# Ordering and pacing of the indirect row sends into the expert table on the GpSimd queue

A Trainium2 kernel in raw Bass, reviewed for correctness before it was run.

## The reference

~~~python
import numpy as np
import jax
import jax.numpy as jnp
def _softmax(x, axis=-1):
    return jax.nn.softmax(x, axis=axis)
def _gelu(x):
    return jax.nn.gelu(x, approximate=True)
def _silu(x):
    return jax.nn.silu(x)
def _sigmoid(x):
    return jax.nn.sigmoid(x)
def _layernorm(x, axis=-1, eps=1e-05):
    m = jnp.mean(x, axis=axis, keepdims=True)
    v = jnp.var(x, axis=axis, keepdims=True)
    return (x - m) / jnp.sqrt(v + eps)
def _scatter_add(tgt, idx, src, axis=0):
    return tgt.at[idx].add(src)
def _segment_sum(src, seg, n):
    return jax.ops.segment_sum(src, seg, n)
kernel_name = 'mk_flamingo_gated_d2_seqx_r8_934323'
def setup_inputs(seed: int=0):
    np.random.seed(seed)
    _w = jnp.asarray
    def _rec_inputs():
        import jax
        import jax.numpy as jnp
        _rk = jax.random.key(seed)
        x = 4.136e-05 + 0.9999 * jax.random.normal(jax.random.fold_in(_rk, 1), (4, 512, 128), jnp.float32)
        _lenS = 512 - jax.random.randint(jax.random.fold_in(_rk, 7), (4,), 0, max(1, 512 // 4) + 1, jnp.int32)
        _lenS2 = 77 - jax.random.randint(jax.random.fold_in(_rk, 8), (4,), 0, max(1, 77 // 4) + 1, jnp.int32)
        _ctx_1024P = jax.random.normal(jax.random.fold_in(_rk, 11), (4, 16, 128), jnp.float32)
        _ctx_1024c = jax.random.dirichlet(jax.random.fold_in(_rk, 511), 0.3 * jnp.ones((16,), jnp.float32), (4, 77))
        _ctx_1024t = jnp.einsum('bsk,bkd->bsd', _ctx_1024c, _ctx_1024P)
        _ctx_1024t = _ctx_1024t * jax.lax.rsqrt(jnp.mean(jnp.square(_ctx_1024t)) + 1e-12) * 0.953939
        ctx_1024 = -0.000125008 + 0.999885 * (_ctx_1024t + 0.3 * jax.random.normal(jax.random.fold_in(_rk, 611), (4, 77, 128), jnp.float32))
        _validS = jnp.arange(512)[None, :] < _lenS[:, None]
        _validS2 = jnp.arange(77)[None, :] < _lenS2[:, None]
        _causal = jnp.tril(jnp.ones((512, 512), dtype=bool))
        mask_1x1xSxS2_bk1 = jnp.broadcast_to(_validS2[0:1, None, None, :], (1, 1, 512, 77))
        _g = jax.random.normal(jax.random.fold_in(_rk, 9001), (2, 2), jnp.float32)
        _g = jnp.sign(_g) * jnp.maximum(jnp.abs(_g), 1.0) + (_g == 0) * 1.0
        g_xattn = _g[0]
        g_ffn = _g[1]
        return (x, ctx_1024, mask_1x1xSxS2_bk1, g_xattn, g_ffn)
    x, ctx_1024, mask_1x1xSxS2_bk1, g_xattn, g_ffn = _rec_inputs()
    def _L0_xattn_setup():
        import jax, jax.numpy as jnp
        import numpy as np
        B, TB, TH, D = (32, 128, 32, 128)
        key = jax.random.key(seed)
        kb, kh, kw = jax.random.split(key, 3)
        b = jax.random.normal(kb, (B, TB, D), dtype=jnp.float32)
        h = jax.random.normal(kh, (B, TH, D), dtype=jnp.float32)
        W_b = jax.random.normal(kw, (1, D, D), dtype=jnp.float32) * (1.0 / np.sqrt(D))
        return {'b': b, 'h': h, 'W_b': W_b}
    _L0_xattn_all = _L0_xattn_setup()
    _L0_xattn_in = {k: v for k, v in _L0_xattn_all.items() if k in ('W_b',)}
    del _L0_xattn_all
    def _L0_ffn_setup():
        import jax, jax.numpy as jnp
        import numpy as np
        QMAX = 127.0
        def _ste_round(v):
            return v + jax.lax.stop_gradient(jnp.round(v) - v)
        def _act_fake_quant(x, clip_factor):
            scale = jax.nn.sigmoid(clip_factor) * jnp.max(jnp.abs(x)) / QMAX
            return jnp.clip(_ste_round(x / scale), -QMAX - 1.0, QMAX) * scale
        def _weight_fake_quant(w):
            scale = jnp.max(jnp.abs(w), axis=1, keepdims=True) / QMAX
            return jnp.clip(_ste_round(w / scale), -QMAX - 1.0, QMAX) * scale
        key = jax.random.key(seed)
        k1, k2, k3, k4 = jax.random.split(key, 4)
        B, S, H, I = (8, 1024, 128, 352)
        return {'x': jax.random.normal(k1, (B, S, H), dtype=jnp.float32), 'clip_x': jnp.full((1,), 4.0, dtype=jnp.float32), 'clip_down': jnp.full((1,), 4.0, dtype=jnp.float32), 'w_gate': jax.random.normal(k2, (I, H), dtype=jnp.float32) * 0.02, 'w_up': jax.random.normal(k3, (I, H), dtype=jnp.float32) * 0.02, 'w_down': jax.random.normal(k4, (H, I), dtype=jnp.float32) * 0.02}
    _L0_ffn_all = _L0_ffn_setup()
    _L0_ffn_in = {k: v for k, v in _L0_ffn_all.items() if k in ('clip_x', 'clip_down', 'w_gate', 'w_up', 'w_down')}
    del _L0_ffn_all
    def _L1_xattn_setup():
        import jax, jax.numpy as jnp
        import numpy as np
        D_MODEL = 128
        NUM_HEADS = 16
        D_K = D_MODEL // NUM_HEADS
        def _split(x):
            B, S, _ = x.shape
            return x.reshape(B, S, NUM_HEADS, D_K).transpose(0, 2, 1, 3)
        key = jax.random.key(seed)
        ks = jax.random.split(key, 8)
        B, S = (2, 256)
        query = jax.random.normal(ks[0], (B, S, D_MODEL), dtype=jnp.float32)
        k_in = jax.random.normal(ks[1], (B, S, D_MODEL), dtype=jnp.float32)
        value = jax.random.normal(ks[2], (B, S, D_MODEL), dtype=jnp.float32)
        mask = jnp.triu(jnp.ones((S, S), dtype=bool), k=1)[None, None, :, :]
        scale = 1.0 / np.sqrt(D_MODEL)
        W_q = jax.random.normal(ks[3], (D_MODEL, D_MODEL), dtype=jnp.float32) * scale
        W_k = jax.random.normal(ks[4], (D_MODEL, D_MODEL), dtype=jnp.float32) * scale
        W_v = jax.random.normal(ks[5], (D_MODEL, D_MODEL), dtype=jnp.float32) * scale
        W_o = jax.random.normal(ks[6], (D_MODEL, D_MODEL), dtype=jnp.float32) * scale
        return {'query': query, 'key': k_in, 'value': value, 'mask': mask, 'W_q': W_q, 'W_k': W_k, 'W_v': W_v, 'W_o': W_o}
    _L1_xattn_all = _L1_xattn_setup()
    _L1_xattn_in = {k: v for k, v in _L1_xattn_all.items() if k in ('W_q', 'W_k', 'W_v', 'W_o')}
    del _L1_xattn_all
    def _L1_ffn_setup():
        import jax, jax.numpy as jnp
        import numpy as np
        TOP_K = 2
        key = jax.random.key(seed)
        k1, k2, k3, k4 = jax.random.split(key, 4)
        B, S, H, F, E = (2, 256, 128, 352, 8)
        hidden_states = jax.random.normal(k1, (B, S, H), dtype=jnp.float32)
        wqkv = jax.random.normal(k2, (3 * E, H), dtype=jnp.float32) * 0.02
        w1 = jax.random.normal(k3, (E, 2 * F, H), dtype=jnp.float32) * 0.02
        w2 = jax.random.normal(k4, (E, H, F), dtype=jnp.float32) * 0.02
        return {'hidden_states': hidden_states, 'wqkv': wqkv, 'w1': w1, 'w2': w2}
    _L1_ffn_all = _L1_ffn_setup()
    _L1_ffn_in = {k: v for k, v in _L1_ffn_all.items() if k in ('wqkv', 'w1', 'w2')}
    del _L1_ffn_all
    return {'x': x, 'ctx_1024': ctx_1024, 'mask_1x1xSxS2_bk1': mask_1x1xSxS2_bk1, 'g_xattn': g_xattn, 'g_ffn': g_ffn, 'L0_xattn_W_b': _L0_xattn_in['W_b'], 'L0_ffn_clip_x': _L0_ffn_in['clip_x'], 'L0_ffn_clip_down': _L0_ffn_in['clip_down'], 'L0_ffn_w_gate': _L0_ffn_in['w_gate'], 'L0_ffn_w_up': _L0_ffn_in['w_up'], 'L0_ffn_w_down': _L0_ffn_in['w_down'], 'L1_xattn_W_q': _L1_xattn_in['W_q'], 'L1_xattn_W_k': _L1_xattn_in['W_k'], 'L1_xattn_W_v': _L1_xattn_in['W_v'], 'L1_xattn_W_o': _L1_xattn_in['W_o'], 'L1_ffn_wqkv': _L1_ffn_in['wqkv'], 'L1_ffn_w1': _L1_ffn_in['w1'], 'L1_ffn_w2': _L1_ffn_in['w2']}
def reference(x, ctx_1024, mask_1x1xSxS2_bk1, g_xattn, g_ffn, L0_xattn_W_b, L0_ffn_clip_x, L0_ffn_clip_down, L0_ffn_w_gate, L0_ffn_w_up, L0_ffn_w_down, L1_xattn_W_q, L1_xattn_W_k, L1_xattn_W_v, L1_xattn_W_o, L1_ffn_wqkv, L1_ffn_w1, L1_ffn_w2):
    import jax
    import jax.numpy as jnp
    def _L0_xattn_ref(b, h, W_b):
        import jax, jax.numpy as jnp
        import numpy as np
        B, TB, TH, D = (32, 128, 32, 128)
        W = W_b[0]
        hW = jnp.einsum('bqd,de->bqe', h, W)
        scores = jnp.einsum('bqe,bke->bqk', hW, b)
        attn = jax.nn.softmax(scores, axis=-1)
        ctx = jnp.einsum('bqk,bkd->bqd', attn, b)
        return ctx
    def _L0_ffn_ref(x, clip_x, clip_down, w_gate, w_up, w_down):
        import jax, jax.numpy as jnp
        import numpy as np
        QMAX = 127.0
        def _ste_round(v):
            return v + jax.lax.stop_gradient(jnp.round(v) - v)
        def _act_fake_quant(x, clip_factor):
            scale = jax.nn.sigmoid(clip_factor) * jnp.max(jnp.abs(x)) / QMAX
            return jnp.clip(_ste_round(x / scale), -QMAX - 1.0, QMAX) * scale
        def _weight_fake_quant(w):
            scale = jnp.max(jnp.abs(w), axis=1, keepdims=True) / QMAX
            return jnp.clip(_ste_round(w / scale), -QMAX - 1.0, QMAX) * scale
        xq = _act_fake_quant(x, clip_x[0])
        gate = jnp.einsum('bsh,ih->bsi', xq, _weight_fake_quant(w_gate))
        up = jnp.einsum('bsh,ih->bsi', xq, _weight_fake_quant(w_up))
        h = _act_fake_quant(jax.nn.silu(gate) * up, clip_down[0])
        return jnp.einsum('bsi,hi->bsh', h, _weight_fake_quant(w_down))
    def _L1_xattn_ref(query, key, value, mask, W_q, W_k, W_v, W_o):
        import jax, jax.numpy as jnp
        import numpy as np
        D_MODEL = 128
        NUM_HEADS = 16
        D_K = D_MODEL // NUM_HEADS
        def _split(x):
            B, S, _ = x.shape
            return x.reshape(B, S, NUM_HEADS, D_K).transpose(0, 2, 1, 3)
        Q = _split(query @ W_q.T)
        K = _split(key @ W_k.T)
        V = _split(value @ W_v.T)
        scores = jnp.einsum('bhqd,bhkd->bhqk', Q, K) / jnp.sqrt(jnp.float32(D_K))
        scores = jnp.where(mask, -jnp.inf, scores)
        attn_w = jax.nn.softmax(scores, axis=-1)
        attn_w = jnp.nan_to_num(attn_w, nan=0.0)
        out = jnp.einsum('bhqk,bhkd->bhqd', attn_w, V)
        B, _, Sq, _ = out.shape
        merged = out.transpose(0, 2, 1, 3).reshape(B, Sq, D_MODEL)
        return merged @ W_o.T
    def _L1_ffn_ref(hidden_states, wqkv, w1, w2):
        import jax, jax.numpy as jnp
        import numpy as np
        TOP_K = 2
        b, s, h = hidden_states.shape
        E = w1.shape[0]
        mixed = hidden_states @ wqkv.T
        q, k, v = jnp.split(mixed, 3, axis=-1)
        q = q.astype(jnp.float32)
        k = k.astype(jnp.float32)
        v = v.astype(jnp.float32)
        attn = jax.nn.softmax(q[..., :, None] * k[..., None, :], axis=-1)
        logits = jnp.einsum('bsej,bsj->bse', attn, v).reshape(-1, E)
        top_logits, idx = jax.lax.top_k(logits, TOP_K)
        scores = jax.nn.softmax(top_logits.astype(jnp.float32), axis=-1).astype(hidden_states.dtype)
        N = b * s
        x = hidden_states.reshape(N, h)
        token_ids = jnp.repeat(jnp.arange(N), TOP_K)
        expert_ids = idx.reshape(-1)
        x_rep = x[token_ids]
        out = jnp.zeros_like(x_rep)
        for e in range(E):
            h1 = x_rep @ w1[e].T
            a, g = jnp.split(h1, 2, axis=-1)
            he = jax.nn.silu(a) * g @ w2[e].T
            out = out + jnp.where((expert_ids == e)[:, None], he, jnp.zeros((), out.dtype))
        out = out * scores.reshape(-1, 1)
        combined = out.reshape(N, TOP_K, h).sum(axis=1)
        return combined.reshape(b, s, h)
    x = x + jnp.tanh(g_xattn[0]) * _L0_xattn_ref(ctx_1024, _layernorm(x, axis=-1), L0_xattn_W_b)
    x = x + jnp.tanh(g_ffn[0]) * _L0_ffn_ref(_layernorm(x, axis=-1), L0_ffn_clip_x, L0_ffn_clip_down, L0_ffn_w_gate, L0_ffn_w_up, L0_ffn_w_down)
    x = x + jnp.tanh(g_xattn[1]) * _L1_xattn_ref(_layernorm(x, axis=-1), ctx_1024, ctx_1024, mask_1x1xSxS2_bk1, L1_xattn_W_q, L1_xattn_W_k, L1_xattn_W_v, L1_xattn_W_o)
    x = x + jnp.tanh(g_ffn[1]) * _L1_ffn_ref(_layernorm(x, axis=-1), L1_ffn_wqkv, L1_ffn_w1, L1_ffn_w2)
    return x
_drawn_inputs = setup_inputs
def setup_inputs(seed=0):
    import zlib
    import numpy as np
    out = dict(_drawn_inputs(seed))
    spreads = {'g_ffn': (-1.0, 0.6)}
    factors = {'L0_ffn_w_gate': 8.0,
     'L0_ffn_w_up': 8.0,
     'L0_ffn_w_down': 8.0,
     'L1_ffn_wqkv': 8.0,
     'L1_ffn_w1': 8.0,
     'L1_ffn_w2': 8.0}
    for name, (base, spread) in spreads.items():
        noise = np.random.default_rng([zlib.crc32(name.encode()), seed]).standard_normal(out[name].shape)
        drawn = base * np.exp(spread * noise) if base else spread * noise
        out[name] = jnp.asarray(drawn.astype(out[name].dtype))
    for name, factor in factors.items():
        out[name] = (out[name] * factor).astype(out[name].dtype)
    return out
~~~

## The kernel before

This version passed the check below.

Parts that the change does not touch are left out, as marked.

~~~python
from contextlib import ExitStack
import numpy as np
import concourse.bass as bass
from concourse import mybir
F32, BF16, I8, I32, U32, U8 = (mybir.dt.float32, mybir.dt.bfloat16, mybir.dt.int8, mybir.dt.int32,
                               mybir.dt.uint32, mybir.dt.uint8)
ALU = mybir.AluOpType
ACT = mybir.ActivationFunctionType
AX = mybir.AxisListType
P = 128
EPS = 1e-5
QMAX = 127.0
BIG = 1e30
FLOOR = -1e29
TINY = 1e-30
RSQRT_SEED = float(0x5F3759DF)
def flamingo_kernel(nc, x, ctx_rows, ctxT, mask, scal, wbT, w_gate, w_up, w_down,
                    wqT, wkT, wvT, woT, wqkvT, w1T, w2T, out):
    NB, S, D = x.shape
    KS = ctx_rows.shape[1]
    TB = S // P
    NT = NB * TB
    F = w_gate.shape[0]
    FC = [(c * P, min(P, F - c * P)) for c in range((F + P - 1) // P)]
    NF = len(FC)
    E = w1T.shape[0]
    H, DH = 16, 8
    HG = 32 // DH
    GC = HG * KS
    NG = H // HG
    HK = H * KS
    THIRD = (GC + 2) // 3
    HCH = [(g * GC + t * THIRD, min(THIRD, GC - t * THIRD)) for t in range(3) for g in range(NG)]
    HEADS = [(c0 // KS, (c0 + n - 1) // KS) for c0, n in HCH]
    NCH = len(HCH)
    HU = H // 2 * KS
    TOK = NB * S
    TILES_E = TOK // P
    NULL = E * TILES_E
    NTILE = (2 * TOK + E * (P - 1)) // P
    ROW = D + 16
    RING = 8
    XRING = 18
    SENT = (2, 4)
    WARM = 6
    FULL = [-((E * (P - 1) - 2 * S * (b + 1)) // P) for b in (1, 2)]
    PHASES = [(0, FULL[0]), (FULL[0], FULL[1]), (FULL[1], NTILE)]
    NPART = 3
    KM = NPART * H
    KROWS = KM + KS
    HS = S // 2
    TR = NCH // NG
    NOWHERE = 2 * TOK
    tbl = nc.dram_tensor("expert_rows", ((NULL + 1) * P, ROW), F32, kind="Internal").ap()
    planes = nc.dram_tensor("expert_out", (2 * TOK, D), F32, kind="Internal").ap()
    ctx = ExitStack()
    with ctx:
        def sb(name, shape, dt=F32):
            return ctx.enter_context(nc.sbuf_tensor(name, shape, dt))
        def sem(name):
            return ctx.enter_context(nc.semaphore(name))
        duo = ctx.enter_context(nc.psum_tensor("duo", [P, 2, 512], F32))
        bank = [ctx.enter_context(nc.psum_tensor(f"bank{i}", [P, 512], F32)) for i in range(2)] + [duo[:, 0, :], duo[:, 1, :]]
        wide = ctx.enter_context(nc.psum_tensor("wide", [P, 4, 512], F32))
# ... lines 65 to 93 left out
        NH = NB * NF * S
# ... lines 95 to 115 left out
        LAP = NF * P - F
# ... lines 117 to 127 left out
        slot = sb("slot", [P, 2, NT], I32)
        blank = sb("blank", [P, 3, ROW])
        cntf = sb("cntf", [1, E]); cnti = sb("cnti", [1, E], I32); tls = sb("tls", [1, E]); tend = sb("tend", [1, E])
        begin = sb("begin", [1, E + 1]); taken = sb("taken", [1, E]); upto = sb("upto", [1, E + 1]); gain = sb("gain", [1, E])
# ... lines 132 to 158 left out
            sem(n) for n in ("am_ready", "amT_psum", "amr_ready", "amb_psum", "qscale_ready"))
        h8_ready, hb_ready, gu_psum, sil_ready, hid_ready = (
            sem(n) for n in ("h8_ready", "hb_ready", "gu_psum", "sil_ready", "hid_ready"))
        hid8_ready, hidb_ready, dn_psum, dn_ready = sem("hid8_ready"), sem("hidb_ready"), sem("dn_psum"), sem("dn_ready")
        q_psum, q_ready = sem("q_psum"), sem("q_ready")
        sC_psum, max_ready, split_ready, comb_psum, combT_ready, mneg_copied, pick_made = (
            sem(n) for n in ("sC_psum", "max_ready", "split_ready", "comb_psum", "combT_ready", "mneg_copied", "pick_made"))
        sT_psum, pT_ready, pv_psum, e_gate = sem("sT_psum"), sem("pT_ready"), sem("pv_psum"), sem("e_gate")
        ln_ready, rE_ready, oT_ready, wo_psum, xC_ready = (
            sem(n) for n in ("ln_ready", "rE_ready", "oT_ready", "wo_psum", "xC_ready"))
        mix_psum, qkm_ready, qke_ready, gd_ready, ge_ready, ohs_ready, rank_psum, slot_ready = (
            sem(n) for n in ("mix_psum", "qkm_ready", "qke_ready", "gd_ready", "ge_ready", "ohs_ready", "rank_psum", "slot_ready"))
        pay2_ready, mix_read, rank_read = sem("pay2_ready"), sem("mix_read"), sem("rank_read")
        blank_ready, tbl_blank, rows_sent = sem("blank_ready"), sem("tbl_blank"), [sem("rows_sent0"), sem("rows_sent1")]
        turns_ready = sem("turns_ready")
        e_load = [sem(f"e_load{i}") for i in range(XRING)]
        e_scat = [sem(f"e_scat{i}") for i in range(XRING)]
        e_hT_psum, e_hT, e_w1, e_sil, e_hid, e_w2, e_y = (
            sem(n) for n in ("e_hT_psum", "e_hT", "e_w1", "e_sil", "e_hid", "e_w2", "e_y"))
        lap_zero = sem("lap_zero")
        w1_load = [sem(f"w1_load{i}") for i in range(RING)]
        y_load = [sem("y_load0"), sem("y_load1")]
        out_ready, out_sent = sem("out_ready"), sem("out_sent")
        x_v = x.rearrange("b (p j) d -> b p j d", p=P)
        out_v = out.rearrange("b (p j) d -> b p j d", p=P)
        pl_v = planes.rearrange("(k b p j) d -> k b p j d", k=2, b=NB, p=P)
        tbl_v = tbl.rearrange("(p n r) c -> p n (r c)", p=P, r=3)
        quads = [("max", 0, j) for j in range(TB)]
        for b in range(NB):
            for t in range(TR):
                quads.append(("exp", b, t))
                if b + 1 < NB and t < 2:
                    quads += [("max", b + 1, 2 * t), ("max", b + 1, 2 * t + 1)]
        quad_no = {q: n for n, q in enumerate(quads)}
        pairs = [wide[:, 0:2, :], wide[:, 2:4, :], duo[:]]
        def pair(kind, b, k, i):
            return pairs[(2 * quad_no[kind, b, k] + i) % 3]
        def emptied(place):
            kind, b, k = quads[place // 2]
            if kind == "max":
                return max_ready, 2 * (TB * b + k) + place % 2 + 1
            return pT_ready, NG * (TR * b + k) + 2 * (place % 2 + 1)
        def obank(b, half):
            return bank[2] if b == NB - 1 and half else bank[1][:]
        def sbank(b):
            return wide[:, 3, :] if b % 2 else bank[1][:]
        rsqrt_turns = [NB + b for b in range(NB - 1)] + list(range(2 * NB, 3 * NB + 2)) + [4 * NB - 1]
        def keys(t):
            return slice(THIRD * t, THIRD * t + HCH[NG * t][1])
        def xb(b):
            return xs[:, b * TB:(b + 1) * TB, :]
        block = ctx.enter_context(nc.Block())
        @block.sync
        def _(sp):
            for b in range(NB):
                sp.dma_start(xb(b), x_v[b]).then_inc(ld_x[b], 16)
            for w, k in ((w_gate, 0), (w_up, NF)):
                sp.dma_start(wgu[:, k:k + 2, :], w[0:2 * P, :].rearrange("(c p) d -> p c d", p=P)).then_inc(ld_wb, 16)
                sp.dma_start(wgu[0:FC[-1][1], k + 2, :], w[2 * P:F, :]).then_inc(ld_wb, 16)
            sp.dma_start(wd[:], w_down).then_inc(ld_wb, 16)
            for t, w in ((wqT_s, wqT), (wkT_s, wkT), (wvT_s, wvT), (woT_s, woT), (wqkv_s, wqkvT)):
                sp.dma_start(t[:], w).then_inc(ld_wc, 16)
            sp.dma_start(msk[:], mask.rearrange("(p j) k -> p j k", p=P)).then_inc(ld_wc, 16)
            sp.wait_ge(va_ready, 1)
            sp.wait_ge(vblk_zero, 1)
            for c, (c0, n) in enumerate(HCH):
                for hd in range(HEADS[c][0], HEADS[c][1] + 1):
                    a, z = max(c0, hd * KS), min(c0 + n, (hd + 1) * KS)
                    l = hd % HG
                    sp.dma_start(vblk[a - c0:z - c0, c, :, l * DH:(l + 1) * DH],
                                 va[a - hd * KS:z - hd * KS, :, hd * DH:(hd + 1) * DH]).then_inc(vblk_ready, 16)
            w2v = w2_s[:].rearrange("p (e c d) -> p e c d", e=E, c=NF)
            for c, (f0, n) in enumerate(FC):
                sp.dma_start(w2v[P - n:P, :, c, :], w2T[:, f0:f0 + n, :].rearrange("e f d -> f e d")).then_inc(ld_exp, 16)
            def numbers(of, i, n, most):
                _, vs = nc.values_load_multi_w_load_instructions(
                    of[0:1, bass.ds(i, n)], engines=[mybir.EngineType.SP], min_val=0, max_val=most,
                    skip_runtime_bounds_check_because="the vector engine takes the minimum with the last one before it stores them")
                return vs
            def load_w1(i, e):
                if i >= RING:
                    sp.wait_ge(e_w1, i - RING + 1)
                sp.dma_start(w1r[:, i % RING, :], w1T[bass.ds(e, 1), :, :].rearrange("e d f -> d (e f)")).then_inc(w1_load[i % RING], 16)
            def load_x(i, r):
                if i >= XRING:
                    sp.wait_ge(e_scat[i % XRING], 16 * (i // XRING))
                sp.dma_start(mpay[:, i % XRING, :], tbl[bass.ds(r, P), :]).then_inc(e_load[i % XRING], 16)
            for k, (first, end) in enumerate(PHASES):
                sp.wait_ge(turns_ready, k + 1)
                for g in range(first, end, RING):
                    n = min(RING, end - g)
                    es, rs = numbers(expi, g, n, E - 1), numbers(rowi, g, n, NULL * P)
                    ahead = 4 if g == first else 0
                    for m in range(ahead):
                        load_w1(g + m, es[m])
                    if g == first:
                        if k == 0:
                            sp.wait_ge(pv_psum, 2 * (NB - 1))
                            sp.wait_ge(rows_sent[0], 32 * TB)
                            sp.wait_ge(rows_sent[1], 32 * TB)
                        else:
                            sp.wait_ge(rows_sent[(k + 1) % 2], 64 * TB)
                    for m in range(n):
                        if m >= ahead:
                            load_w1(g + m, es[m])
                        load_x(g + m, rs[m])
            for j in range(XRING):
                sp.wait_ge(e_scat[j], 16 * len(range(j, NTILE, XRING)))
            for b in range(NB):
                if b >= 2:
                    sp.wait_ge(out_ready, b - 1)
                for k in range(2):
                    sp.dma_start(yb[:, b % 2, :, k, :], pl_v[k, b]).then_inc(y_load[b % 2], 16)
            for b in range(NB):
                sp.wait_ge(out_ready, b + 1)
                sp.dma_start(out_v[b], xb(b)).then_inc(out_sent, 16)
            sp.wait_ge(out_sent, 16 * NB)
        @block.gpsimd
        def _(pool):
            n_chain = [0]
            def link(ins):
                n_chain[0] += 1
                ins.then_inc(pool_chain, 1)
                pool.wait_ge(pool_chain, n_chain[0])
            link(pool.memset(ident[:], 0.0))
            link(pool.affine_select(out=ident[:], in_=ident[:], compare_op=ALU.not_equal, fill=1.0, base=0,
                                    pattern=[[-1, P]], channel_multiplier=1))
            pool.tensor_copy(identb[:], ident[:]).then_inc(ident_made, 1)
            pool.wait_ge(ident_made, 1)
            pool.memset(wgu[FC[-1][1]:, NF - 1::NF, :], 1.0).then_inc(pads_made, 1)
            pool.wait_ge(pads_made, 1)
            pool.memset(onesf[:], 1.0).then_inc(consts_made, 1)
            pool.wait_ge(consts_made, 1)
            link(pool.affine_select(out=before[:], in_=onesf[:], compare_op=ALU.is_gt, fill=0.0, base=0,
                                    pattern=[[1, P]], channel_multiplier=-1))
            for t, p_, c_, n_ in ((headof, 1, -DH, H),):
                link(pool.memset(t[:], 1.0))
                link(pool.affine_select(out=t[:], in_=t[:], compare_op=ALU.is_ge, fill=0.0, base=0,
                                        pattern=[[c_, n_]], channel_multiplier=p_))
                link(pool.affine_select(out=t[:], in_=t[:], compare_op=ALU.is_ge, fill=0.0, base=DH - 1,
                                        pattern=[[-c_, n_]], channel_multiplier=-p_))
            link(pool.memset(tiny[:], TINY))
            pool.memset(onesb[:], 1.0).then_inc(consts_made, 1)
            pool.wait_ge(consts_made, 2)
            pool.iota(iota8[:], [[0, TB], [1, E]], base=0, channel_multiplier=0, allow_small_or_imprecise_dtypes=True)
            pool.iota(region[:], [[0, TB], [TILES_E * P, E]], base=0, channel_multiplier=0,
                      allow_small_or_imprecise_dtypes=True)
            pool.iota(tokid[:], [[TOK, 2], [S, NB], [1, TB]], base=0, channel_multiplier=TB)
            link(pool.memset(hones[:], 1.0))
            hv = hones[:].rearrange("p t (l d) -> p t l d", l=HG)
            link(pool.affine_select(out=hv, in_=hv, compare_op=ALU.is_ge, fill=0.0, base=0,
                                    pattern=[[THIRD, TR], [-KS, HG], [0, DH]], channel_multiplier=1))
            link(pool.affine_select(out=hv, in_=hv, compare_op=ALU.is_ge, fill=0.0, base=KS - 1,
                                    pattern=[[-THIRD, TR], [KS, HG], [0, DH]], channel_multiplier=-1))
            def rsqrt(n):
                turn_ = rsqrt_turns.index(n) + 1
                pool.wait_ge(stats_ready, turn_)
                y, v, t = rstd[:, n, :], rvp[:], rtp[:]
                link(pool.tensor_scalar(v, mv[:, n, :, 1], EPS, None, ALU.add))
                link(pool.tensor_scalar(y.bitcast(I32), v.bitcast(I32), -0.5, RSQRT_SEED, ALU.mult, ALU.add))
                for k in range(3):
                    link(pool.tensor_tensor(t, y, y, ALU.mult))
                    link(pool.tensor_tensor(t, t, v, ALU.mult))
                    link(pool.tensor_scalar(t, t, -0.5, 1.5, ALU.mult, ALU.add))
                    ins = pool.tensor_tensor(y, y, t, ALU.mult)
                    if k < 2:
                        link(ins)
                ins.then_inc(rstd_ready, 1)
                pool.wait_ge(rstd_ready, turn_)
            for n in rsqrt_turns[0:NB - 1]:
                rsqrt(n)
            pool.wait_ge(gu_psum, 1)
            link(pool.tensor_tensor(partof[:], ident[:, 0:H], ident[:, H:2 * H], ALU.add))
            link(pool.tensor_tensor(partof[:], partof[:], ident[:, 2 * H:KM], ALU.add))
            pool.tensor_tensor(pick[:], partof[:, :, None].broadcast_to([P, H, KS]),
                               ident[:, None, KM:KROWS].broadcast_to([P, H, KS]), ALU.add).then_inc(pick_made, 1)
            link(pool.memset(blank[:], 0.0))
            link(pool.memset(blank[:, :, D:D + 1].bitcast(I32), NOWHERE))
            for k in range(3):
                n = ((NULL + 1) // 3 + 2) // 3
                a, z = k * n, min((k + 1) * n, (NULL + 1) // 3)
                pool.dma_start(tbl_v[:, a:z, :], blank[:].rearrange("p r c -> p (r c)")[:, None, :]
                               .broadcast_to([P, z - a, 3 * ROW])).then_inc(tbl_blank, 16)
            pool.iota(begin[:], [[TILES_E, E + 1]], base=0, channel_multiplier=0, allow_small_or_imprecise_dtypes=True)
            pool.memset(taken[:], 0.0)
            pool.memset(upto[:], 0.0)
            pool.iota(turn[:], [[1, NTILE], [0, E]], base=0, channel_multiplier=0, allow_small_or_imprecise_dtypes=True)
            pool.memset(pay[:], 0.0)
            pool.memset(prior[:, 0, :], 0.0).then_inc(consts_made, 1)
            pool.wait_ge(mneg_ready, 1)
            for k in range(2):
                pool.tensor_copy(comb[:, k, :, KM:KROWS], mneg[:]).then_inc(mneg_copied, 1)
            for n in rsqrt_turns[NB - 1:-1]:
                rsqrt(n)
            def send(b):
                pool.wait_ge(slot_ready, b + 1)
                pool.wait_ge(pay2_ready, b + 1)
                for j in range(TB):
                    for k in range(2):
                        t = b * TB + j
                        if 2 * j + k:
                            pool.wait_ge(rows_sent[b % 2], 32 * TB * (b // 2) + 16 * (2 * j + k))
                        pool.indirect_dma_start(tbl, bass.IndirectOffsetOnAxis(ap=slot[:, k, t:t + 1], axis=0),
                                                pay[:, b % 2, k, j, :], None).then_inc(rows_sent[b % 2], 16)
            pool.wait_ge(tbl_blank, 48)
            for b in range(2):
                send(b)
            last_row = pool.to_reg(NOWHERE - 1)
            def scatter(i):
                pool.wait_ge(e_y, i + 1)
                pool.indirect_dma_start(planes, bass.IndirectOffsetOnAxis(ap=mpay[:, i % XRING, D:D + 1].bitcast(I32), axis=0),
                                        my[:, i % XRING, :], None, bounds_check=last_row, oob_is_err=False).then_inc(e_scat[i % XRING], 16)
            rsqrt(rsqrt_turns[-1])
            for i in range(SENT[0]):
                scatter(i)
            send(2)
            for i in range(SENT[0], SENT[1]):
                scatter(i)
            send(3)
            for i in range(SENT[1], NTILE):
                scatter(i)
        @block.scalar
        def _(act):
            def copy_hT(n, dst):
                act.wait_ge(hT_psum, n + 1)
                act.activation(dst, bank[0][:], ACT.Copy).then_inc(hT_ready, 1)
            act.dma_start(wbT_s[:], wbT).then_inc(ld_ctx, 16)
            act.dma_start(ctxT_s[:], ctxT).then_inc(ld_ctx, 16)
            act.dma_start(scl[:], scal[None, :].broadcast_to([P, 6])).then_inc(ld_scal, 16)
            act.dma_start(ctxr[:], ctx_rows.rearrange("b k d -> k b d")).then_inc(ld_ctxr, 16)
            act.wait_ge(ident_made, 1)
            act.activation(vblk[:].rearrange("p c b d -> p c (b d)"), ident[:, None, :].broadcast_to([P, NCH, P]), ACT.Copy,
                           scale=0.0).then_inc(vblk_zero, 1)
            act.activation(w2_s[0:LAP, :].rearrange("p (e c d) -> p e c d", e=E, c=NF)[:, :, NF - 1, :],
                           ident[0:LAP, None, :].broadcast_to([LAP, E, P]), ACT.Copy, scale=0.0).then_inc(lap_zero, 1)
            act.wait_ge(ld_scal, 16)
            act.activation(th[:, 0:4], scl[:, 0:4], ACT.Tanh).then_inc(act_chain, 1)
            act.activation(th[:, 4:6], scl[:, 4:6], ACT.Tanh, scale=0.5).then_inc(gates_ready, 1)
            act.wait_ge(mA_psum, 1)
            act.activation(mA[:], wide[:, 1, 0:NB * KS], ACT.Copy).then_inc(mA_ready, 1)
            def A0(b):
                if b >= 2:
                    act.wait_ge(sA_psum, b - 1)
                copy_hT(b, hT[:, b % 2, :])
            def A1(b):
                act.wait_ge(nmA_ready, b + 1)
                for j in range(TB):
                    ins = act.activation(pA[:, b, j, :], sbank(b)[:, j * KS:(j + 1) * KS], ACT.Exp, bias=nmA[:, b, j:j + 1])
                ins.then_inc(pA_ready, 1)
            def A2(b):
                act.wait_ge(pTA_psum, b + 1)
                if b >= 2:
                    act.wait_ge(oA_psum, b - 1)
                act.activation(pTA[:, b % 2, :], bank[2][0:KS, :], ACT.Copy).then_inc(pTA_ready, 1)
            def weights_B():
                act.wait_ge(wq8_ready, 1)
                act.activation(wqb[:], wq8[:], ACT.Copy)
                act.activation(wdb[:], wd8[:], ACT.Copy).then_inc(wq_ready, 1)
                act.wait_ge(wT_psum, 1)
                act.wait_ge(wdrow_psum, 1)
                act.activation(wguT[:].rearrange("p c f -> p (c f)"), wide[:, 1, :].bitcast(BF16)[:, 0:2 * NF * P], ACT.Copy)
                for c, (_, n) in enumerate(FC):
                    act.activation(wdT[0:n, c, :], wide[0:n, 2, :].bitcast(BF16)[:, c * P:(c + 1) * P], ACT.Copy)
                act.activation(wdrow[:], wide[:, 2, 2 * P:3 * P], ACT.Copy).then_inc(wT_ready, 1)
            def weights_C():
                act.wait_ge(kv_psum, 1)
                act.wait_ge(hsel_ready, 1)
                for l in range(HG):
                    ins = act.activation(kblk[:, :, l * KS:(l + 1) * KS], wide[:, 1, 0:NB * KS].rearrange("p (b k) -> p b k", b=NB),
                                         ACT.Copy, scale=headsel[:, l:l + 1])
                ins.then_inc(kT_ready, 1)
                act.wait_ge(kv_psum, 2)
                act.activation(va[:], wide[0:KS, 3, :].rearrange("p (b d) -> p b d", b=NB), ACT.Copy).then_inc(va_ready, 1)
            A0(0)
            A0(1)
            A1(0)
            A0(2)
            A2(0)
            A1(1)
            A0(3)
            A2(1)
            A1(2)
            A1(3)
            weights_B()
            A2(2)
            copy_hT(NB, h2T[:, 0, :])
            A2(3)
            copy_hT(NB + 1, h2T[:, 1, :])
            weights_C()
            for b in range(2, NB):
                copy_hT(NB + b, h2T[:, b, :])
            for b in range(NB):
                act.wait_ge(h8_ready, b + 1)
                act.activation(hb[:, b, :], h8[:, b, :], ACT.Copy).then_inc(hb_ready, 1)
            for u in range(NB * NF):
                c, n = u % NF, FC[u % NF][1]
                act.wait_ge(gu_psum, u + 1)
                if u >= 2:
                    act.wait_ge(hid_ready, u - 1)
                act.activation(sil[0:n, u % 2, :], wide[0:n, 2 * (u % 2), :], ACT.Silu, scale=gus[0:n, c:c + 1]).then_inc(sil_ready, 1)
            for b in range(NB):
                act.wait_ge(hid8_ready, b + 1)
                for c, (_, n) in enumerate(FC):
                    act.activation(hidb[0:n, b, c, :], hid8[0:n, b, c, :], ACT.Copy).then_inc(hidb_ready, 1)
            def copy_q(b):
                act.wait_ge(q_psum, b + 1)
                act.activation(qT[:, b, :], bank[1][:], ACT.Copy).then_inc(q_ready, 1)
            for b in range(NB):
                copy_hT(2 * NB + b, hT[:, b % 2, :])
                copy_q(b)
            def copy_comb(b):
                act.wait_ge(comb_psum, b + 1)
                act.activation(combT[0:KROWS, b % 2, :], bank[0][:].bitcast(BF16)[0:KROWS, 0:S], ACT.Copy).then_inc(combT_ready, 1)
            def expT(b, t, pair_no):
                if pair_no == 0:
                    act.wait_ge(sT_psum, TR * b + t + 1)
                    if b == 0 and t == 0:
                        act.wait_ge(dn_psum, NB)
                    if b >= 2 and t == 0:
                        act.wait_ge(pv_psum, 2 * (b - 1))
                for i in range(2):
                    c = NG * t + 2 * pair_no + i
                    w = HCH[c][1]
                    act.activation(pT[0:w, (NCH * b + c) % (2 * NCH), :], pair("exp", b, t, pair_no)[0:w, i, :], ACT.Exp,
                                   scale=float(DH) ** -0.5).then_inc(pT_ready, 1)
            def recip(b, half):
                n = 2 * b + half
                act.wait_ge(pv_psum, n + 1)
                if n >= 2:
                    act.wait_ge(oT_ready, n - 1)
                act.activation(lnS[:, n % 2, :], obank(b, half)[:, HS:S], ACT.Ln, bias=tiny[:]).then_inc(ln_ready, 1)
                act.wait_ge(ln_ready, n + 1)
                act.activation(rE[:, n % 2, :], lnS[:, n % 2, :], ACT.Exp, scale=-1.0).then_inc(rE_ready, 1)
            def router(b, step):
                if step == 0:
                    copy_hT(3 * NB + b, hT[:, b % 2, :])
                    act.wait_ge(h_ready, 3 * NB + b + 1)
                    if b >= 2:
                        act.wait_ge(rows_sent[b % 2], 32 * TB * (b // 2))
                    act.activation(pay[:, b % 2, 1, :, 0:D], pay[:, b % 2, 0, :, 0:D], ACT.Copy).then_inc(pay2_ready, 1)
                if step == 1:
                    act.wait_ge(qkm_ready, b + 1)
                    act.activation(qk[:], qk[:], ACT.Exp).then_inc(qke_ready, 1)
                if step == 2:
                    act.wait_ge(gd_ready, b + 1)
                    act.activation(ge[:], gd[:], ACT.Exp).then_inc(ge_ready, 1)
            act.add_instruction(mybir.InstLoadActFuncSet(name=nc.get_next_instruction_name(), act_func_set_id=6, ins=[], outs=[],
                                                         engine=mybir.EngineType.Activation))
            copy_comb(0)
            for b in range(NB):
                for i in range(2):
                    expT(b, 0, i)
                if b >= 2:
                    router(b - 2, 1)
                if b >= 1:
                    recip(b - 1, 0)
                if 1 <= b < NB - 1:
                    recip(b - 1, 1)
                for i in range(2):
                    expT(b, 1, i)
                if b == NB - 1:
                    recip(b - 1, 1)
                if b >= 2:
                    router(b - 2, 2)
                expT(b, 2, 0)
                if b + 1 < NB:
                    copy_comb(b + 1)
                expT(b, 2, 1)
                if 1 <= b < NB - 1:
                    router(b - 1, 0)
            recip(NB - 1, 0)
            router(NB - 2, 0)
            recip(NB - 1, 1)
            act.add_instruction(mybir.InstLoadActFuncSet(name=nc.get_next_instruction_name(), act_func_set_id=0, ins=[], outs=[],
                                                         engine=mybir.EngineType.Activation))
            router(NB - 2, 1)
            def e_copy_hT(i):
                act.wait_ge(e_hT_psum, i + 1)
                if i >= 2:
                    act.wait_ge(e_w1, i - 1)
                act.activation(mhT[:, i % 2, :], bank[3][:, 0:P], ACT.Copy).then_inc(e_hT, 1)
            def e_tanh(i):
                act.wait_ge(e_gate, i + 1)
                if i >= 2:
                    act.wait_ge(e_hid, i - 1)
                act.activation(mth[:, i % 2], wide[:, 2 * (i % 2), 0:NF * P].rearrange("p (c t) -> p c t", c=NF),
                               ACT.Tanh, scale=0.5).then_inc(e_sil, 1)
            def e_scale(i):
                act.wait_ge(e_w2, i + 1)
                if i >= XRING:
                    act.wait_ge(e_scat[i % XRING], 16 * (i // XRING))
                act.activation(my[:, i % XRING, :], bank[1 + i % 2][:, 0:D], ACT.Copy,
                               scale=mpay[:, i % XRING, D + 1:D + 2]).then_inc(e_y, 1)
            def first(i):
                e_copy_hT(i)
                e_copy_hT(i + 1)
            def tile(i, end):
                if i + 2 < end:
                    e_copy_hT(i + 2)
                if i + 1 < end:
                    e_tanh(i + 1)
                e_scale(i)
                if i == 2:
                    router(NB - 1, 0)
                if i == 4:
# ... lines 564 to 900 left out
        def _(dve):
# ... lines 902 to 1131 left out
            def router(b, step, half=None):
                pb = pay[:, b % 2]
                if step == 0:
                    if b >= 2:
                        dve.wait_ge(rows_sent[b % 2], 32 * TB * (b // 2))
                    normalise(3 * NB + b, pb[:, 0, :, 0:D])
                if step == 1 and half in (None, 0):
# ... lines 1139 to 1288 left out
def kernel(**inputs):
# ... lines 1290 to 1310 left out
    args = [nc.dram_tensor(f"in_{n}", a.shape, _mybir.dt.from_np(a.dtype), kind="ExternalInput").ap() for n, a in arrays.items()]
    out = nc.dram_tensor("out_0", (4, 512, 128), _mybir.dt.float32, kind="ExternalOutput").ap()
# ... lines 1313 to 1316 left out
~~~

## The change

Each batch sends eight blocks of 128 payload rows into `expert_rows` by indirect DMA. Until now each send waited for the one before it to land, which put a full DMA completion latency between consecutive sends. The change lets the eight sends of a batch overlap and spaces them with a short chained GpSimd memset of a scratch tile that is no longer needed. Consumers keep waiting for the whole batch through `rows_sent`.

~~~diff
--- before.py
+++ after.py
@@ -355,12 +355,12 @@
                 pool.wait_ge(pay2_ready, b + 1)
                 for j in range(TB):
                     for k in range(2):
                         t = b * TB + j
-                        if 2 * j + k:
-                            pool.wait_ge(rows_sent[b % 2], 32 * TB * (b // 2) + 16 * (2 * j + k))
                         pool.indirect_dma_start(tbl, bass.IndirectOffsetOnAxis(ap=slot[:, k, t:t + 1], axis=0),
                                                 pay[:, b % 2, k, j, :], None).then_inc(rows_sent[b % 2], 16)
+                        if 2 * j + k < 2 * TB - 1:
+                            link(pool.memset(blank[:], 0.0))
             pool.wait_ge(tbl_blank, 48)
             for b in range(2):
                 send(b)
             last_row = pool.to_reg(NOWHERE - 1)
~~~

## The check

The check is the build for the chip, then a run in the instruction-level simulator with its race detector on. The run must end, and the outputs must be finite and agree with the reference within bounds. The ways it can end:

A. it passes
B. a data race: two accesses to the same memory (SBUF, PSUM or DRAM) that nothing orders, a PSUM bank conflict among them
C. a semaphore race: a wait that different increments can meet, or an increment or clear that is not ordered with a wait and can change what the wait sees
D. deadlock or hang: instructions wait on each other for ever, whether the build finds the cycle, the simulator stops, or the run times out
E. NaN or inf turns up in an output or on the way
F. wrong values: finite, but they differ from the reference by more than the check allows
G. a read of memory that was never written or still holds another tile's data, or an access out of bounds
H. the build refuses the kernel: no space, an operand or instruction that the hardware rules do not allow, or a check of the builder such as low-precision accumulation
I. the chip stops the program with an error

## The review, before the run

**Row writes into `tbl` (least trusted place).** The removed line `pool.wait_ge(rows_sent[b % 2], 32 * TB * (b // 2) + 16 * (2 * j + k))` ordered the sends inside a batch. Eight indirect writes to `tbl` may now be in flight together, and the Trainium skill's DMA page says one queue does not order DMAs. The question is therefore whether any two touch the same bytes.
- Each (token, choice) pair has its own row in its expert's region. Rows are `ROW` = 144 fp32 = 576 bytes, so distinct slots are disjoint.
- The earlier version already left such writes unordered. The last send of batch 0 was not waited for by batch 1's first send, which skipped the wait.
- `scatter(i)` also writes `planes` back to back, with only `e_y` between. That passed, so the detector does not treat indirect writes as covering the whole tensor.

**Blank fill before the sends.** Three DMAs write `tbl`, 16 each, and `pool.wait_ge(tbl_blank, 48)` needs all three. The sends stay behind them.

**`blank`.** Its only visible readers are those three DMAs, complete at 48. The new `memset` erases the `NOWHERE` marker only after it has been copied into the table. No later refill from `blank` appears. Memset against memset is ordered by `link`, which waits for each one.

**`rows_sent` counts.** TB = 4, so a batch makes 8 sends × 16 = 128 = `32 * TB`.
- Semaphore 0 reaches 128 after batch 0 and 256 after batch 2. Semaphore 1 does the same for batches 1 and 3.
- The remaining waits are on whole totals. SP waits 128 on both for phase 0, then 256 on semaphore 0, then 256 on semaphore 1. ACT and DVE wait 128 before batches 2 and 3.
- No wait on an intermediate value is left in the code shown, so the completion order of the eight does not matter.
- Batch 2 cannot help reach the first 128. `send(2)` waits `pay2_ready` 3, and ACT gives that only after `act.wait_ge(rows_sent[b % 2], 32 * TB * (b // 2))`. Batch 3 is guarded the same way.
- `ld_wb`, `tbl_blank` and `y_load` already sum several in-flight DMAs into one semaphore.

**`pay` and `slot`.** The sends read `pay[:, b % 2, k, j, :]`. DVE overwrites part 0 and ACT part 1 only after 128 on that parity. `slot[:, k, t:t + 1]` has separate columns for each t, so a later batch does not replace offsets still in use.

**`tbl` reads.** `load_x` stays behind the batch totals. Phase 0 takes `FULL[0]` = 9 tiles, the guaranteed full count after 2048 rows: (2048 − 1016) / 128 = 8.06, rounded up. Batches 2 and 3 write other rows while those loads run, as before.

**`pool_chain`.** Seven memsets per send give 28 extra increments. `link` advances `n_chain` in Python and waits for the new value, so the later `rsqrt(rsqrt_turns[-1])` uses consistent numbers. A foreign wait on this semaphore would be a risk, but none is visible.

**Deadlock.** The memset depends only on GpSimd itself. The order of `rsqrt`, the `SENT` scatters, `send(2)` and `send(3)` is unchanged, and no engine gains a wait on another.

**Descriptor pressure.** Eight sends of 128 rows make about 1024 row transfers. The blank fill already queues 128 × 43 = 5504 runs on the same queue with no wait between its three DMAs.

**Build rules and numerics.** The memset is the same SBUF instruction used earlier on this tile. It touches no PSUM and does no arithmetic. Payload, offsets and destinations are unchanged, so the table contents should be identical.

The residual doubt is how the detector treats several unordered indirect writes to one DRAM tensor. The batch-0/batch-1 boundary and the scatters argue that it accepts disjoint rows.

Chances: A 86%, B 6%, C 3%, D 1%, E 0.5%, F 1.5%, G 1%, H 0.5%, I 0.5%.

Forecast: A

## The result

The version passed the check. It also gave the right result on a Trainium2 chip.

## An earlier try

An earlier version of this change failed with a data race:

~~~text
RaceCondition: Single-core race (core 0)
WRITE(blank) without proper synchronization with prior op WRITE(blank) which is Pool instruction #166, but this WRITE is only synchronized with Pool instructions through #164.
Prior Instruction I-1075 :  PL Memset out=[dt.float32@blank_set:[[432, 128], [1, 432]]] mode=Const constant=0 
Current Instruction I-1079 :  PL Memset out=[dt.float32@blank_set:[[432, 128], [1, 432]]] mode=Const constant=0 
~~~

From that version to this one:

~~~diff
--- before.py
+++ after.py
@@ -353,19 +353,19 @@
             def send(b):
                 pool.wait_ge(slot_ready, b + 1)
                 pool.wait_ge(pay2_ready, b + 1)
                 for j in range(TB):
                     for k in range(2):
                         t = b * TB + j
                         pool.indirect_dma_start(tbl, bass.IndirectOffsetOnAxis(ap=slot[:, k, t:t + 1], axis=0),
                                                 pay[:, b % 2, k, j, :], None).then_inc(rows_sent[b % 2], 16)
                         if 2 * j + k < 2 * TB - 1:
-                            pool.memset(blank[:], 0.0)
+                            link(pool.memset(blank[:], 0.0))
             pool.wait_ge(tbl_blank, 48)
             for b in range(2):
                 send(b)
             last_row = pool.to_reg(NOWHERE - 1)
             def scatter(i):
                 pool.wait_ge(e_y, i + 1)
                 pool.indirect_dma_start(planes, bass.IndirectOffsetOnAxis(ap=mpay[:, i % XRING, D:D + 1].bitcast(I32), axis=0),
                                         my[:, i % XRING, :], None, bounds_check=last_row, oob_is_err=False).then_inc(e_scat[i % XRING], 16)
             rsqrt(rsqrt_turns[-1])
~~~

## Why

**The spacer memsets.** The new line `link(pool.memset(blank[:], 0.0))` rewrites one tile seven times per batch, 28 times in all. `link` adds 1 to `pool_chain` and then makes GpSimd wait for that count, so each memset has finished before GpSimd goes on.

The earlier try decides how much this matters. There the line was a bare `pool.memset(blank[:], 0.0)`, and the check refused it with "WRITE(blank) without proper synchronization with prior op WRITE(blank)". Both instructions sit on the Pool queue and both store 0.0, yet program order on one engine did not count as synchronization. Adding `link` was the only difference, and the version with it passes.

**`blank` against its earlier readers.** Three fill DMAs read `blank`, each with `.then_inc(tbl_blank, 16)`. `pool.wait_ge(tbl_blank, 48)` stands before the first `send(b)`, so all three have landed before any spacer overwrites the tile and its `NOWHERE` marker. A memset placed above that wait, or a wait for 32, could leave a fill still reading the tile while it changes (not run).

**Writes to `tbl`.** The spacer does not order the sends. A finished memset says nothing about a DMA, and the Trainium skill's page on DMA bandwidth and descriptors says that DMAs on one queue may complete out of order. All eight indirect writes of a batch can therefore be in flight together, and batch 1's may join batch 0's, since `send(1)` waits for no `rows_sent` total. This is harmless if their rows differ: each (token, choice) pair is meant to have its own row of `ROW` = 144 floats, so no send reads or overwrites another's bytes. A repeated slot would make the surviving row depend on timing (not run). The ranking code that makes `slot` is left out, so uniqueness is read from the design and from the correct outputs.

The version before already let batch 0's last send and batch 1's first send overlap, because that first send waited for no `rows_sent` count, and it passed.

**The counts.** With TB = 4, a batch adds 8 × 16 = 128 to its `rows_sent` semaphore.
- The readers shown wait only for whole batches: `32 * TB` = 128 for phase 0, then `64 * TB` = 256. The guards `act.wait_ge(rows_sent[b % 2], 32 * TB * (b // 2))` and its DVE twin wait for 128 at b = 2 and b = 3.
- With several DMAs in flight on one semaphore, only a full total says that particular data has landed. A remaining wait such as the removed `16 * (2 * j + k)` could be met by increments of different sends (not run).
- The next batch of the same parity cannot fill a total early. `send(2)` first waits for `pay2_ready` at 3, and ACT gives that increment only after `rows_sent[0]` has reached 128. `send(3)` is held the same way on the other semaphore.

**Reuse of `pay`.** From batch 2 on, the code shown has DVE write part 0 and ACT write part 1 of the parity buffer only behind those same totals, so no send still reads the buffer at those writes.

**Not settled.** The pass does not show whether the detector compares the actual rows of indirect writes or treats such writes more loosely. A version with no spacer at all was not run, so the need for the memset is not shown. No timing is shown either.

## On a chip

The Trainium skill's page on DMA bandwidth and descriptors says that nothing orders DMAs across the 16 engines, so a simulator pass alone leaves open how the overlapping sends land on silicon. The chip run gave the right result, which closes that for the run made. How near the unwaited sends, eight from one batch or more where two batches overlap, come to the Pool queue's descriptor space, and whether the change saves time, rests on nothing shown.

## The review in hindsight

The forecast was right. The deciding steps were "Memset against memset is ordered by `link`, which waits for each one" and the count showing that no wait on an intermediate value of `rows_sent` is left in the code shown. The first is what the earlier try confirms: without `link` the check reports a race on `blank`. The review checked the readers of `blank` against `tbl_blank` at 48 and showed with `pay2_ready` why batch 2 cannot help reach the first 128.

One inference is too strong. From the passing scatters it concludes that "the detector does not treat indirect writes as covering the whole tensor". A pass shows only that those writes were accepted, not on what ground. The review also states that each pair has its own row without noting that the code which computes `slot` is left out. It kept the detector's treatment of these writes as its residual doubt, which was the fair place for it.

## What to carry to other kernels

When waits between DMAs on one semaphore are removed, check that every remaining wait asks for a full total and that no later DMA can add to the semaphore before that total is reached. A GpSimd instruction put in as a spacer that rewrites the same tile needs its own ordering: the check refused two unchained GpSimd writes of the same tile, though they were on one queue and stored the same value. A spacer does not order the DMAs around it, so unless something else orders those DMAs their destinations must be disjoint on their own account.
